# A change to a kernel

A Trainium2 kernel in raw Bass. Each change is traced through the code before it is run; then its result is given, and at the end why.

## The inputs

From the reference program:

~~~python
kernel_name = 'mk_seq_postln_d1_jaxref_r8_4d3ddc'
~~~

The reference program's inputs, by name, type and shape:

~~~text
L0_attn_x: float32 [16, 512, 128]
L0_attn_Wq: float32 [128, 128]
L0_attn_Wk: float32 [128, 128]
L0_attn_Wv: float32 [128, 128]
L0_attn_Wo: float32 [128, 128]
L0_attn_bo: float32 [128]
L0_ffn_gamma: float32 [128]
L0_ffn_beta: float32 [128]
L0_ffn_Wg: float32 [8, 128]
L0_ffn_W1: float32 [8, 128, 512]
L0_ffn_b1: float32 [8, 512]
L0_ffn_W2: float32 [8, 512, 128]
L0_ffn_b2: float32 [8, 128]
~~~

## The kernel

This version passes the check below. Parts that the changes do not touch are left out, as marked.

~~~python
from contextlib import ExitStack
import concourse.bass as bass
from concourse import mybir
F32 = mybir.dt.float32
F32R = mybir.dt.float32r
BF16 = mybir.dt.bfloat16
I32 = mybir.dt.int32
ALU = mybir.AluOpType
ACT = mybir.ActivationFunctionType
AX = mybir.AxisListType
P = 128
HD = 8
# ... lines 13 to 16 left out
class At:
    def __init__(self, value, parity, loop):
        self.value, self.parity, self.loop = value, parity % 2, loop
    def plus(self, k):
        return At(self.value + k, self.parity + k, self.loop)
    def exists(self, n):
        return self.loop or 0 <= self.value < n
# ... lines 24 to 27 left out
def need(eng, sem, per, b, n, passed=None):
    if b.loop or b.value * per + n > 0:
        if passed is None:
            eng.wait_ge(sem, b.value * per + n)
        else:
            wait_apart(eng, passed, sem, b.value * per + n)
def build_program(nc, x, wq, wk, wv, wo, bo, gamma, beta, wg, w1, b1, w2, b2, out):
    NB, S, D = x.shape
    E, _, F = w1.shape
    NH = D // HD
    QB = S // P
    FC = F // P
# ... lines 40 to 43 left out
    REG = [n + P for n in SEG]
    BASE = [0, E * REG[0] + E * P]
    TILES = [n * TOPK // P + E for n in SEG]
    TILE0 = [0, TILES[0]]
    NT = sum(TILES)
    PAIRS = 3 * NH - 5
    SCALE = float(HD) ** -0.5
    GH = 4
    UNITS = 3 * NH // 2
    AUNITS = 3 * NH // 2
# ... lines 54 to 59 stand in the diff
    rows_d = nc.dram_tensor("rows_d", (BASE[1] + E * REG[1] + E * P, ROW), F32, kind="Internal").ap()
    y_d = nc.dram_tensor("y_d", (T * TOPK, D), F32, kind="Internal").ap()
    qk_d = nc.dram_tensor("qk_d", (2, 2, 2, P, S), F32, kind="Internal").ap()
    w1_d = nc.dram_tensor("w1_d", (E, P, F), F32, kind="Internal").ap()
    w2_d = nc.dram_tensor("w2_d", (E, F, D), F32, kind="Internal").ap()
    att_d = nc.dram_tensor("att_d", (16, HD, NH, S // 16), F32, kind="Internal").ap()
    x2_d = nc.dram_tensor("x2_d", (NB, P, QB * D), F32, kind="Internal").ap()
    with ExitStack() as ctx:
        def sb(name, shape, dt=F32):
            return ctx.enter_context(nc.sbuf_tensor(name, shape, dt))
# ... lines 70 to 72 left out
        def sem(name):
            if name not in sems:
                sems[name] = ctx.enter_context(nc.semaphore(name))
            return sems[name]
        kside = sb("kside", [P, 2, 2, NH // GH, S], F32R)
# ... lines 78 to 111 left out
        halfneg = sb("halfneg", [P, QB])
        lg = sb("lg", [P, QB, E])
        rt = sb("rt", [P, 12, QB, E])
# ... lines 115 to 120 left out
        tile_i = sb("tile_i", [P, NT], I32)
        tile_f = sb("tile_f", [P, NT])
        used_i = sb("used_i", [P, 2, E], I32)
        spare_ones = sb("spare_ones", [P, 2])
# ... lines 125 to 134 stand in the diff
        xs = sb("xs", [P, RING, ROW])
        values_of = [vpad[:, k].rearrange("p b h c -> p (b h c)") for k in range(2)]
        ht = values_of[0].rearrange("p (r c n) -> p r c n", r=4, c=FC)
        ys = values_of[1][:, 0:RING * D].rearrange("p (r d) -> p r d", r=RING)
        xst = values_of[1][:, RING * D:RING * D + 4 * P].rearrange("p (r n) -> p r n", r=4)
        zrow = sb("zrow", [P, ROW])
        plan = sb("plan", [1, 3, NT])
        plan_i = sb("plan_i", [1, 2, NT], I32)
        cnt = sb("cnt", [1, 2, 6, E])
        cnt_i = sb("cnt_i", [1, 2, 3, E], I32)
        flat = probs[:, :, :].rearrange("p r n -> p (r n)")
        y_t = flat[:, 0:8 * S].rearrange("p (r n) -> p r n", r=4)
        x2_t = flat[:, 8 * S:12 * S].rearrange("p (r n) -> p r n", r=4)
# ... lines 148 to 154 stand in the diff
        ps_v = pb("ps_v", [P, 512])
        ps_m = pb("ps_m", [P, 512])
        QSTART = [0, P, 2 * P, 3 * P]
        def of_unit(m, u):
# ... lines 159 to 184 left out
        def iterations(eng, body, first=-1):
            for i in range(first, NB + 3):
# ... lines 187 to 190 left out
        def segment(n):
            return 0 if n < TILE0[1] else 1
        def expert_steps(i, h):
            if i.loop or i.value < NB or (i.value == NB and h < 5):
# ... lines 195 to 205 stand in the diff
            return t.unsqueeze(1).broadcast_to([P, *shape, t.shape[-1]])
        def along(t, n):
            return t.unsqueeze(len(t.shape)).broadcast_to([*t.shape, n])
# ... lines 209 to 230 left out
        def place_side(sp, b, what, hl):
            name = "qk"[what]
            need(sp, sem(f"{name}_stored{hl}"), 16, b, 16, sem("sp_passed"))
            for part in range(3):
                if ((0, 0, 1), (0, 1, 0))[what][part] != hl:
                    continue
                of = qk_d[b.parity, what, hl].rearrange("(g e y) n -> e y g n", e=2, y=2 * HD)
                for e in range(2):
                    row = 2 * part + e
                    to = kside[row:P:RSTEP, b.parity, e] if what else qside[b.parity][row:P:RSTEP]
                    sp.dma_start(to.bitcast(F32), of[e]).then_inc(sem(name + "_placed"), 16)
        def body_sp(sp, i):
            nxt, prev, ahead = i.plus(1), i.plus(-1), i.plus(2)
            if ahead.exists(NB):
                need(sp, sem("xbo_ready"), 1, i, 1, sem("sp_passed"))
                need(sp, ready("xT"), 1, i, 1, sem("sp_passed"))
                sp.dma_start(xin[:, ahead.parity], x_rows[bass.ds(ahead.value * S, S), :].rearrange(
                    "(i p) d -> p i d", p=P)).then_inc(sem(f"x_in{ahead.parity}"), 16)
            if nxt.exists(NB):
# ... lines 250 to 252 left out
                need(sp, sem("scores_ready"), UNITS, i, 0, sem("sp_passed"))
                if i.exists(NB):
                    need(sp, sem("max_scores"), AUNITS, i, 1, sem("sp_passed"))
                first = not i.loop and i.value < 0
                if i.loop or i.value > 0:
                    sp.dma_start(qside[nxt.parity][SPARE:P:MSTEP, :, :].bitcast(F32),
                                 kside[SPARE + 1:P:MSTEP, nxt.parity, 0].bitcast(F32)).then_inc(sem("q_cleared"), 16)
# ... lines 260 to 262 left out
                if not first:
# ... lines 264 to 266 left out
                if not first:
                    place_side(sp, nxt, 0, 0)
                    place_side(sp, nxt, 0, 1)
            if i.loop or i.value < NB:
                store_x2(sp, prev.plus(-1))
                store_attention(sp, prev)
                load_attention(sp, prev)
        def store_x2(sp, b):
# ... lines 275 to 277 left out
            sp.dma_start(x2_d[bass.ds(b.value, 1)].rearrange("a p n -> (a p) n"),
# ... lines 279 to 295 left out
        def _(sp):
# ... lines 297 to 310 left out
                    sp.dma_start(rows_d[row:row + P, :], zrow[:, :]).then_inc(sem("pad_tiles"), 16)
            sp.dma_start(w1_d, w1).then_inc(sem("experts_out"), 16)
            sp.dma_start(w2_d, w2).then_inc(sem("experts_out"), 16)
# ... lines 314 to 322 stand in the diff
                else:
                    for side in "qk":
                        for hl in range(2):
                            sp.wait_ge(sem(f"{side}_stored{hl}"), 16 * NB)
                    for e in range(E):
                        sp.wait_ge(sem("scores_ready"), UNITS * (NB - 1) + E + 5 + e)
                        sp.dma_start(w2_s[:, e], w2_d[e].rearrange("(c p) d -> p c d", p=P)).then_inc(
                            sem("experts_in"), 16)
            def pad_ends(k):
                sp.wait_ge(sem("ends_ready"), k + 1)
                for e in range(E):
                    row = sp.value_load(cnt_i[0:1, k, 2, e:e + 1], min_val=BASE[k],
                                        max_val=BASE[k] + E * REG[k] - P)
                    sp.dma_start(rows_d[bass.ds(row, P), :], zrow[:, :]).then_inc(sem("pad_tiles"), 16)
            def load_tile(m):
                if m >= NT:
                    return
                k = segment(m)
                if m == TILE0[k]:
                    sp.wait_ge(sem("plan_ready"), k + 1)
                    sp.wait_ge(sem("rows_sent"), 16 * TOPK * QB * FIRST[k + 1])
                    sp.wait_ge(sem("pad_tiles"), 16 * (2 * E + E * (k + 1)))
                if m >= RING:
# ... lines 346 to 352 stand in the diff
                body_sp(sp, i)
                if not i.loop and i.value == NB - 1:
                    load_experts(1)
                    pad_ends(0)
                    for m in range(AHEAD):
                        load_tile(m)
                if not i.loop and i.value >= NB:
                    for h in range(NH):
                        if h == 5:
                            store_x2(sp, i.plus(-2))
                        if h == 8:
                            store_attention(sp, i.plus(-1))
                        if h == 11:
                            load_attention(sp, i.plus(-1))
                        if h == 9 and i.value == NB + 2:
                            pad_ends(1)
                        for n in expert_steps(i, h):
                            load_tile(n + AHEAD)
            iterations(sp, body, first=0)
            def load_last(b):
                if b in (0, FIRST[1]):
                    tiles = TILE0[1] if b == 0 else NT
# ... lines 375 to 382 left out
            def store_last(b):
                sp.wait_ge(sem("o_ready"), b + 1)
                sp.dma_start(out_rows[b * S:(b + 1) * S, :].rearrange("(i p) d -> p i d", p=P),
                             o_t[:, b % 4]).then_inc(sem(f"stored{b % 4}"), 16)
            for n in STEPS:
                load_tile(n + AHEAD)
# ... lines 389 to 395 stand in the diff
                if b is not None and b + 4 < FIRST[1]:
                    load_last(b + 4)
                if n == NT + 1:
# ... lines 399 to 403 left out
        def _(pool):
# ... lines 405 to 417 left out
            pool.memset(halfneg[:], -0.5)
# ... lines 419 to 437 left out
            for k in range(2):
                pool.iota(used_i[:, k], pattern=[[REG[k], E]], base=BASE[k], channel_multiplier=0)
                pool.iota(tile_i[:, TILE0[k]:TILE0[k] + TILES[k]], pattern=[[1, TILES[k]]], base=0,
# ... lines 441 to 452 left out
            def body(i):
                nxt, prev, rb, late = i.plus(1), i.plus(-1), i.plus(-2), i.plus(-3)
                for h in range(NH):
                    if i.exists(NB):
                        need(pool, sem("exp_done"), UNITS, i, 3 * (h // 2) + 2 + h % 2, sem("pool_passed"))
# ... lines 458 to 461 left out
                    if rb.exists(NB) and 7 <= h <= 9:
                        make_rows(pool, rb, h - 7)
                    if late.exists(NB) and 6 <= h <= 13:
# ... lines 465 to 469 left out
                        pool.indirect_dma_start(
                            rows_d, bass.IndirectOffsetOnAxis(ap=slot[:, late.parity, k, q:q + 1], axis=0),
                            xn[:, late.parity, q, k, :], None).then_inc(sem("rows_sent"), 16)
                    if nxt.exists(NB) and h == 15:
# ... lines 474 to 477 left out
                        pool.tensor_tensor(xbo[:, nxt.parity], xin[:, nxt.parity], across(bo_b[:], QB),
                                           ALU.add).then_inc(sem("xbo_ready"), 1)
# ... lines 480 to 482 left out
                    if rb.exists(NB):
                        if h == 3:
                            need(pool, sem("xc_ready"), 1, rb, 0, sem("pool_passed"))
                            rstd(pool, rb, 1)
                        if h == 4:
# ... lines 488 to 494 stand in the diff
                pool.wait_ge(sem("ys_ready"), n + 1)
                pool.indirect_dma_start(
                    y_d, bass.IndirectOffsetOnAxis(ap=xs[:, n % RING, D:D + 1].bitcast(I32), axis=0),
                    ys[:, n % RING, :], None, bounds_check=T * TOPK - 1,
                    oob_is_err=False).then_inc(sem(f"sent{n % RING}"), 16)
            def rstd(pool, b, which):
                need(pool, sem(f"var{which}"), 1, b, 1, sem("pool_passed"))
                v, r, s, t, n, m = (rs[:, which, k, :] for k in range(6))
                pool.tensor_scalar(n, mv[:, which, :, 0], -1.0, None, ALU.mult)
                for k, step in enumerate((
                        lambda: pool.tensor_scalar(v, mv[:, which, :, 1], EPS, None, ALU.add),
                        lambda: pool.tensor_tensor(r, v, halfneg[:], ALU.pow),
                        lambda: pool.tensor_tensor(s, r, r, ALU.mult),
                        lambda: pool.tensor_tensor(s, s, v, ALU.mult),
                        lambda: pool.tensor_scalar(s, s, -0.5, 1.5, ALU.mult, ALU.add),
                        lambda: pool.tensor_tensor(t, r, s, ALU.mult),
                        lambda: pool.tensor_tensor(m, n, t, ALU.mult))):
# ... lines 512 to 514 left out
            def make_rows(pool, b, part):
                if part == 0:
                    need(pool, sem("xc_ready"), 1, b, 1, sem("pool_passed"))
                    pool.tensor_tensor(xc[:], xc[:], across(gam_b[:], QB), ALU.mult).then_inc(sem("xn_steps"), 1)
                if part == 1:
                    need(pool, ready("nT"), 1, b.plus(-1), 0, sem("pool_passed"))
                    pool.tensor_copy(xn[:, b.parity, :, :, D].bitcast(I32), dest[:]).then_inc(sem("xn_steps"), 1)
                    need(pool, sem("xn_steps"), 4, b, 2, sem("pool_passed"))
                    pool.tensor_tensor(xn[:, b.parity, :, 0, 0:D], xc[:], across(bet_b[:], QB),
                                       ALU.add).then_inc(sem("xn_steps"), 1)
                    pool.tensor_scalar(dest[:], dest[:], float(TOPK * S), None, ALU.add).then_inc(sem("xn_steps"), 1)
                if part == 2:
                    need(pool, sem("xn_steps"), 4, b, 4, sem("pool_passed"))
# ... lines 528 to 556 stand in the diff
            def body(i):
                nxt, prev, rb = i.plus(1), i.plus(-1), i.plus(-2)
                for h in range(NH):
                    if h == 4 and prev.exists(NB):
# ... lines 561 to 563 left out
                    for u in range(3):
                        if i.exists(NB):
                            if h % 4 == 0 and u == 0:
                                need(act, sem("pv_done"), 4, i, h // 4 - 1)
                            part = {(0, 0): 0, (0, 2): 1, (1, 1): 2}.get((h % 2, u))
                            if part is not None:
                                need(act, sem("scores_ready"), UNITS, i, 3 * (h // 2) + part + 1)
                                nc.scalar.activation(of_unit(h // 2, part),
                                                     ring[:, 2 * part % 3, :, (0, P, P)[part]:S],
                                                     ACT.Exp, scale=SCALE).then_inc(sem("exp_done"), 1)
                        if u != 1 and h in (0, 1) and rb.exists(NB):
                            if h == 0 and u == 0:
                                need(act, sem("x2_ready"), 1, rb, 0)
                            normalize(rb, 0, 2 * h + u // 2, x1, ysum, "x1_ready")
                        if u != 1 and h in (5, 6) and rb.exists(NB):
                            if h == 5 and u == 0:
                                need(act, sem("xn_ready"), 1, rb, 0)
                            normalize(rb, 1, 2 * (h - 5) + u // 2, xc, x1, "xc_ready")
                        if u == 1:
                            middle(act, h, i, nxt, prev, rb)
# ... lines 584 to 594 left out
            def copy_v(act, b):
                need(act, ready("v"), 1, b, 1)
                need(act, sem("pv_done"), 4, b.plus(-1), 0)
# ... lines 598 to 603 left out
            def normalize(b, which, q, dst, src, done):
                if q == 0:
                    need(act, sem(f"rstd{which}"), 7, b, 7)
                ins = nc.scalar.activation(dst[:, q, :], src[:, q, :], ACT.Identity,
                                           bias=rs[:, which, 5, q:q + 1], scale=rs[:, which, 3, q:q + 1])
# ... lines 609 to 614 left out
            def middle(act, h, i, nxt, prev, rb):
# ... lines 616 to 633 left out
                        nc.scalar.activation(khl[:, 0], ps_m[:], ACT.Copy).then_inc(sem("k_high"), 1)
                if rb.exists(NB):
                    if h == 10:
                        need(act, ready("nT"), 1, rb, 1)
# ... lines 638 to 646 stand in the diff
                    if h == 7:
                        need(act, ready("aT"), 1, prev, 1)
                        need(act, sem("att_stored"), 16 * HD, prev, 0)
                        nc.scalar.activation(attt[:].rearrange("p (r o) -> p o r", r=16),
                                             ps_m[:].rearrange("p (o r) -> p o r", r=16),
                                             ACT.Copy).then_inc(freed("aT"), 1)
            def hidden(n):
                if n >= NT:
# ... lines 655 to 658 left out
                if n == TILE0[segment(n)]:
                    act.wait_ge(sem("plan_ready"), segment(n) + 1)
                e = act.value_load(plan_i[0:1, 1, n:n + 1], min_val=0, max_val=E - 1)
                act.wait_ge(sem("h_ready"), n + 1)
                if n >= 4:
                    act.wait_ge(sem("y_ready"), n - 3)
                for c in range(FC):
                    ins = nc.scalar.activation(ht[:, n % 4, c, :], ps_a[:, n % 4, c * P:(c + 1) * P],
                                               ACT.Gelu_apprx_tanh,
                                               bias=b1_s[:, bass.ds(e, 1), c:c + 1].rearrange("p a b -> p (a b)"))
                ins.then_inc(sem("ht_ready"), 1)
            iterations(act, body)
# ... lines 671 to 688 stand in the diff
        def _(pe):
            turn = {}
            def misc(i, name, off, place):
                b = i.plus(off)
                if not b.exists(NB):
                    return
                at = IN_TURN.index((name, off, place))
                for back in range(1, len(IN_TURN)):
                    n2, off2, place2 = IN_TURN[(at - back) % len(IN_TURN)]
                    b2_ = i.plus(off2 - (1 if at - back < 0 else 0))
# ... lines 699 to 701 left out
                if not i.loop and i.value >= NB and (name, i.value) in (("uT", NB), ("nT", NB + 1)):
                    pe.wait_ge(sem("route"), ROUTE * (i.value - 3) + 14)
# ... lines 704 to 750 left out
            def spare(i, mb, h):
                b = i.plus(-2 if h == LG_STEP else -3)
                if h not in (LG_STEP, RK_STEP) or not b.exists(NB):
                    return
                if not mb.exists(NB):
                    pe.wait_ge(sem("max_taken"), AUNITS * NB)
                    need(pe, sem("exp_done"), UNITS, i if i.exists(NB) else At(NB - 1, NB - 1, False),
                         3 * h // 2 + 1 if i.exists(NB) else UNITS)
                if not i.loop and i.value >= NB:
# ... lines 760 to 763 left out
                    elif h == RK_STEP:
                        pe.wait_ge(freed("lg"), b.value + 1)
                if h == LG_STEP:
                    need(pe, freed("nT"), 1, b, 1)
                    need(pe, sem("route"), ROUTE, b.plus(-1), 14)
# ... lines 769 to 772 left out
                    ins.then_inc(ready("lg"), 1)
                    return
                need(pe, sem("route"), ROUTE, b, 12)
# ... lines 776 to 778 left out
                for s in range(QB):
                    ins = pe.matmul(in_spare[:, (s + 1) * E:].rearrange("p (a e) -> p a e", e=E), onesb[:],
                                    across(onehot[:, s, :], QB - s), start=False, stop=(s == QB - 1))
# ... lines 782 to 784 left out
            def half_of(h):
                return slice(HALF * (h % 2), HALF * (h % 2 + 1))
            def scores(i, m, u):
# ... lines 788 to 792 left out
                mb = i if n < 14 else i.plus(1)
                if mb.exists(NB):
                    need(pe, sem("max_taken"), AUNITS, mb, (n + 11) if n < 14 else n - 13)
                else:
                    need(pe, sem("exp_done"), UNITS, i, n - 2)
                    if n == 3 * LG_STEP // 2 + 3:
                        need(pe, freed("lg"), 1, i.plus(-2), 1)
                for kb, q0, c0 in (((0, 0, 0),), ((1, P, P),), ((2, 2 * P, P), (3, 3 * P, 3 * P)))[u]:
                    for half in range(2):
                        rows = half_of(half)
                        ins = pe.matmul(ring[:, 2 * n % 3, half, c0:c0 + S - q0],
                                        kside[rows, i.parity, e, g, kb * P:(kb + 1) * P],
                                        qside[i.parity][rows, g, q0:S], start=True, stop=True)
                ins.then_inc(sem("scores_ready"), 1)
            def maxima(b, n, i, h):
# ... lines 808 to 818 left out
                sb_ = i if r else i.plus(-1)
                if sb_.exists(NB):
                    need(pe, sem("exp_done"), UNITS, sb_, r if r else UNITS)
# ... lines 822 to 827 left out
                for qb, nk, c0 in blocks:
                    for half in range(2):
                        rows = half_of(half)
                        pe.matmul(ring[:, (2 * n + 1) % 3, half, c0:c0 + nk],
                                  qside[b.parity][rows, g, qb * P:(qb + 1) * P],
                                  kside[rows, b.parity, e, g, 0:nk], start=(c0 == 0), stop=False)
                for c in range(2):
                    at = HALF * (1 - c)
                    for half in range(2):
                        rows = half_of(half)
                        to = ring[:, (2 * n + 1) % 3, half, :]
# ... lines 839 to 866 left out
            def body(i):
                for h in range(NH):
                    mb, mg = (i, h // 4 + 2) if h < 8 else (i.plus(1), h // 4 - 2)
# ... lines 870 to 881 left out
                    if h % 4:
                        vb, vg = (i, h // 4 - 1) if h >= 4 else (i.plus(-1), 3)
                        values(vb, vg, ((0,), (1,), (3, 2))[h % 4 - 1])
                    for n in expert_steps(i, h)[1:]:
                        tile(n)
            def first_tiles():
                pe.wait_ge(sem("weights_in"), 16 * WEIGHTS)
# ... lines 889 to 895 stand in the diff
                turn_tile(1)
            def turn_tile(n):
                pe.wait_ge(sem(f"tile_in{n % RING}"), 16 * (n // RING + 1))
                if n == ONE_BANK + 1:
                    pe.wait_ge(sem("route"), ROUTE * (NB - 1) + 14)
                if n >= 1:
                    pe.wait_ge(sem("xst_ready"), n if n <= ONE_BANK else n - 1)
                pe.transpose(turn_bank(n)[:, 0:P], xs[:, n % RING, 0:D], ident[:]).then_inc(
# ... lines 904 to 914 stand in the diff
                if n == TILE0[segment(n)]:
                    pe.wait_ge(sem("plan_ready"), segment(n) + 1)
                e = pe.value_load(plan_i[0:1, 1, n:n + 1], min_val=0, max_val=E - 1)
                pe.wait_ge(sem("ht_ready"), n + 1)
                if n == 1:
                    pe.wait_ge(sem("b1_ready"), 1)
                if n >= 2:
                    pe.wait_ge(sem("ys_ready"), n - 1)
                for c in range(FC):
                    ins = pe.matmul(ps_s[:, n % 2, 0:D], ht[:, n % 4, c, :],
                                    w2_s[:, bass.ds(e, 1), c, :].rearrange("p a d -> p (a d)"),
                                    start=(c == 0), stop=(c == FC - 1))
                ins.then_inc(sem("y_ready"), 1)
            def tile(n):
                if n < NT:
# ... lines 930 to 937 stand in the diff
        @block.vector
        def _(dve):
            dve.wait_ge(sem("ident_ready"), 1)
            def fill_kside(par):
                for e in range(2):
                    ins = nc.vector.tensor_copy(kside[:, par, e].rearrange("p g n -> p (g n)"),
# ... lines 944 to 946 left out
            for e in range(2):
                nc.vector.tensor_reduce(spare_ones[:, e:e + 1], of[:, e], AX.XY, ALU.add).then_inc(
# ... lines 949 to 951 left out
            def maximum(b, n, part):
# ... lines 953 to 955 left out
                qb, nk, c0 = (((3, S, 0),), ((2, 3 * P, 0),), ((1, 2 * P, 2 * P), (0, P, 0)))[n % 3][part]
                s = 2 * (n // 3 % 2)
                ins = nc.vector.tensor_reduce(
                    negmax[:, n // 6 % 2, qb, s:s + 2], ring[:, (2 * n + 1) % 3, :, c0:c0 + nk], AX.X, ALU.max,
                    negate=True)
                if n % 3 < 2 or part == 1:
# ... lines 962 to 964 left out
            def split_max(b, g, low):
# ... lines 966 to 971 left out
                else:
                    need(dve, sem("max_split"), 8, b, 2 * g + 1)
                    nc.vector.tensor_tensor(mhl_of(1), negmax[:, g % 2].rearrange("p q (e f) -> p q e f", e=2),
                                            mhl_of(0).bitcast(F32), ALU.subtract).then_inc(sem("max_split"), 1)
# ... lines 976 to 981 left out
            def low_part(b, side, name, high, stage):
                need(dve, sem(high), 1, b, 1)
                nc.vector.tensor_tensor(side[:, 1], ps_m[:], side[:, 0].bitcast(F32),
                                        ALU.subtract).then_inc(freed(stage), 1)
            def divide(b, k, second):
                of = ps_m[:].rearrange("p (q a c) -> p q a c", q=QB, c=16)
                if not second:
                    need(dve, ready("uT"), 2, b, k + 1)
                    nc.vector.reciprocal(urec[:], of[:, :, :, 8]).then_inc(sem("recip"), 1)
                else:
                    need(dve, sem("recip"), 2, b, k + 1)
                    need(dve, ready("aT"), 1, b, 0)
                    nc.vector.tensor_tensor(att[:, :, 64 * k:64 * k + 64].rearrange("p q (a d) -> p q a d", d=HD),
                                            of[:, :, :, 0:HD], along(urec[:], HD), ALU.mult).then_inc(freed("uT"), 1)
# ... lines 996 to 1001 left out
                for q in range(QB):
                    ins = nc.vector.bn_aggr(mv[:, which, q, :], stats[:, which, q, :])
                ins.then_inc(sem(f"var{which}"), 1)
# ... lines 1005 to 1016 stand in the diff
                lambda b: [V.scalar_tensor_tensor(out=rest, in0=m1, scalar=NEG, in1=lg[:], op0=ALU.mult,
# ... lines 1018 to 1024 stand in the diff
                lambda b: [V.tensor_tensor(onehot[:, 0:QB, :], m1, m2, ALU.add)],
                lambda b: [V.tensor_tensor(place, spare_of(b, 3)[:, 0:QB * E].rearrange("p (q e) -> p q e", e=E),
                                           across(used[:], QB), ALU.add)],
                lambda b: [V.tensor_tensor(used[:], spare_of(b, 3)[:, QB * E:], used[:], ALU.add)],
                lambda b: [V.tensor_tensor(p1, m1, place, ALU.mult), V.tensor_tensor(p2, m2, place, ALU.mult)],
                lambda b: [V.tensor_reduce(z, ex, AX.X, ALU.add)],
                lambda b: [V.scalar_tensor_tensor(out=z, in0=z, scalar=1e-9, in1=e2, op0=ALU.mult, op1=ALU.add)],
                lambda b: [V.tensor_scalar(z, z, 1.0, None, ALU.add)],
                lambda b: [V.reciprocal(g(b, 0), z)],
                lambda b: [V.tensor_tensor(g(b, 1), e2, g(b, 0), ALU.mult)],
# ... lines 1035 to 1048 stand in the diff
                if n == 15:
                    need(dve, sem("gate_exp"), 2, b, 1)
                if n == 16:
# ... lines 1052 to 1058 stand in the diff
                need(dve, sem("route"), ROUTE, b, 15)
                with nc.allow_low_precision(reason="row numbers, whole and under 2**24"):
                    V.tensor_reduce(slot[:, b.parity, 0], p1, AX.X, ALU.add)
                    V.tensor_reduce(slot[:, b.parity, 1], p2, AX.X, ALU.add).then_inc(sem("slot_ready"), 1)
            def body(i):
                nxt, prev, rb, late = i.plus(1), i.plus(-1), i.plus(-2), i.plus(-3)
                for h in range(NH):
                    mb, mg = (i, h // 4 + 2) if h < 8 else (i.plus(1), h // 4 - 2)
                    mu = 6 * mg + 3 * (h % 4 // 2)
                    gb, gg = ((i, 1), (i, 2), (i, 3), (nxt, 0))[h // 4]
                    for half in range(2):
                        at = 2 * h + half
                        if at in (2 * LG_STEP + 1, 2 * RK_STEP + 1) and mb.exists(NB):
                            need(dve, sem("max_scores"), AUNITS, mb, mu + 2)
                        if at == 2 * LG_STEP + 1 and rb.exists(NB):
                            need(dve, ready("lg"), 1, rb, 1)
                            V.tensor_copy(lg[:], spare_of(rb, 2)[:, 0:QB * E].rearrange(
                                "p (q e) -> p q e", e=E)).then_inc(freed("lg"), 1)
                        if at == 2 * RK_STEP + 1:
                            if not i.loop and late.value == FIRST[1]:
                                next_segment()
                            route(late, 12)
                            route(late, 13)
                        if h % 4 == 0 and not half:
                            split_max(gb, gg, False)
                        if h % 2 == 0:
                            maximum(mb, mu + half, 0)
                        else:
                            maximum(mb, mu + 2, half)
                        if h % 4 == 0 and not half:
                            split_max(gb, gg, True)
                        if h % 4 == 1 and not half:
                            copy_max(gb, gg)
                        if at >= 26:
                            route(rb, at - 26)
                        if at < 6:
                            route(late, 6 + at)
                        if at == 10:
                            route(late, 14)
                        if at == 11:
                            rows_of(late)
                        if 12 <= at < 17:
                            route(late, 3 + at)
# ... lines 1102 to 1108 left out
                        if prev.exists(NB):
# ... lines 1110 to 1112 left out
                            if at == 24:
                                need(dve, ready("wo"), 1, prev, 1)
                                need(dve, sem("xbo_ready"), 1, prev, 1)
                                V.tensor_tensor(ysum[:], ps_m[:].rearrange("p (q d) -> p q d", q=QB),
                                                xbo[:, prev.parity], ALU.add).then_inc(freed("wo"), 1)
# ... lines 1118 to 1122 left out
                        if rb.exists(NB):
                            if at == 4:
                                need(dve, sem("x1_ready"), 1, rb, 1)
                                statistics(rb, 1, x1)
                            if at == 5:
                                aggregate(rb, 1)
# ... lines 1129 to 1137 left out
                        for n in expert_steps(i, h)[half:half + 1]:
# ... lines 1139 to 1146 left out
            def next_segment():
                dve.wait_ge(sem("route"), ROUTE * FIRST[1])
# ... lines 1149 to 1151 left out
            def last_segment():
                dve.wait_ge(sem("route"), ROUTE * (NB - 1) + 14)
                link(V.tensor_copy(cnt[:, 1, 5], used[0:1, :]))
                V.tensor_copy(cnt_i[:, 1, 2], cnt[:, 1, 5]).then_inc(sem("ends_ready"), 1)
            def plan_part(k, part):
                c, whole, coef, ends, ones8, end = (cnt[:, k, n] for n in range(6))
                mine = slice(TILE0[k], TILE0[k] + TILES[k])
                expert, row, past = (plan[:, n, mine] for n in range(3))
                number = tile_f[0:1, mine]
                if part == 0:
                    V.memset(ones8, 1.0)
                    link(V.tensor_tensor(c, end, first_row[0:1, k], ALU.subtract))
                    link(V.tensor_scalar(c, c, float(P - 1), None, ALU.add))
# ... lines 1165 to 1167 left out
                    V.tensor_scalar(coef, whole, -float(P), float(REG[k]), ALU.mult, ALU.add)
                    link(V.tensor_tensor_scan(ends, ones8, whole, 0.0, ALU.mult, ALU.add))
                    V.memset(expert, 0.0)
                    link(V.tensor_scalar(row, number, float(P), float(BASE[k]), ALU.mult, ALU.add))
                elif part <= E:
                    e = part - 1
                    V.tensor_scalar(past, number, ends[:, e:e + 1], coef[:, e:e + 1], ALU.is_ge, ALU.mult)
                    link(V.scalar_tensor_tensor(out=expert, in0=number, scalar=ends[:, e:e + 1], in1=expert,
                                                op0=ALU.is_ge, op1=ALU.add))
                    link(V.tensor_tensor(row, row, past, ALU.add))
                else:
                    link(V.tensor_scalar(expert, expert, float(E - 1), None, ALU.min))
                    V.tensor_copy(plan_i[:, 0, mine], row)
# ... lines 1181 to 1203 stand in the diff
                    dve.wait_ge(sem("h_ready"), n - 3)
                V.tensor_copy(xst[:, n % 4, :], turn_bank(n)[:, 0:P]).then_inc(sem("xst_ready"), 1)
            def result(n):
                e = expert_of(n)
                dve.wait_ge(sem("y_ready"), n + 1)
                if n >= RING:
                    dve.wait_ge(sem(f"sent{n % RING}"), 16 * (n // RING))
                V.tensor_tensor(ys[:, n % RING, :], ps_s[:, n % 2, 0:D],
# ... lines 1212 to 1229 stand in the diff
                    dve.wait_ge(sem("z_half"), b + 1)
                yt = y_t[:, r].rearrange("p (q k d) -> p q k d", q=QB, k=TOPK)
                xt2 = x2_t[:, r].rearrange("p (q d) -> p q d", q=QB)
                for q in range(QB):
                    ins = V.scalar_tensor_tensor(out=z_t[:, r, q, :], in0=yt[:, q, k, :],
                                                 scalar=gates[:, b * QB + q, k:k + 1],
                                                 in1=z_t[:, r, q, :] if k else xt2[:, q, :],
                                                 op0=ALU.mult, op1=ALU.add)
# ... lines 1238 to 1243 left out
            def last_aggregate(b):
                dve.wait_ge(sem("zstats"), b + 1)
                for q in range(QB):
                    ins = V.bn_aggr(zmv[:, b % 4, q, :], zst[:, b % 4, q, :])
                ins.then_inc(sem("zvar"), 1)
# ... lines 1249 to 1254 stand in the diff
                for k in range(2):
                    b = last_stage(n, k)
                    if b is not None:
                        add_choice(b, k)
                b = last_stage(n, 2)
                if b is not None:
# ... lines 1261 to 1274 left out
~~~

## The check

Each version is built for the chip and then run in the instruction-level simulator with its race detector on. The run must end, and the outputs must be finite and agree with the reference within bounds. A version can fail by a data race, a semaphore race, a deadlock, NaN or inf, wrong values, a read of memory that it has not written, or a refusal by the build. The simulator fills memory that was never written with NaN and refuses most reads of bytes that still belong to an earlier tile.

## Change 1, to the kernel above

~~~diff
--- before.py
+++ after.py
@@ -54,6 +54,9 @@
     ROUTE = 20
     RING = 12
     WEIGHTS = 6
+    AHEAD = 8
+    LAG = 2
+    LATE = NB - 2
     assert (S, D, NH, QB, FC, E) == (512, 128, 16, 4, 4, 8) and NB % 2 == 0
     x_rows = x.rearrange("b s d -> (b s) d")
     out_rows = out.rearrange("b s d -> (b s) d")
@@ -125,10 +128,12 @@
         slot = sb("slot", [P, 2, TOPK, QB], I32)
         gates = sb("gates", [P, NB * QB, TOPK])
         dest_i = sb("dest_i", [P, QB, TOPK], I32)
+        late_diff = sb("late_diff", [P, NB - LATE, QB, E])
+        late_best = sb("late_best", [P, NB - LATE, QB])
+        late_z = sb("late_z", [P, NB - LATE, QB])
         dest = sb("dest", [P, QB, TOPK])
-        w1_s = kside[:, 0].bitcast(F32).rearrange("p a g n -> p (a g n)").rearrange("p (e f) -> p e f", e=E)
+        w1_t = kside[:, 0].bitcast(F32).rearrange("p a g n -> p (a g n)").rearrange("p (r f) -> p r f", r=AHEAD)
         w2_s = qarea[:, 4:12].bitcast(F32).rearrange("p r n -> p (r n)").rearrange("p (e c d) -> p e c d", e=E, c=FC)
-        w1_t = sb("w1_t", [P, 2, F])
         b1_s = sb("b1_s", [P, E, FC])
         b1_r = sb("b1_r", [E * FC, P])
         b2_b = xin[:, :, :, :].rearrange("p a q d -> p (a q) d")
@@ -148,7 +153,7 @@
         z_t, o_t = (flat[:, 4 * S * k:4 * S * (k + 1)].rearrange("p (r q d) -> p r q d", r=4, q=QB) for k in (3, 4))
         zst = sb("zst", [P, 4, QB, 6])
         zmv = sb("zmv", [P, 4, QB, 2])
-        zrs = sb("zrs", [P, 4, 6, QB])
+        zrs = sb("zrs", [P, 6, 4, QB])
         ring = pb("ring", [P, 3, 2, 512])
         ps_s = ring[:, 0]
         ps_a = ring[:, 1:3].rearrange("p a b n -> p (a b) n")
@@ -195,11 +200,14 @@
                 return ()
             n = 2 * ((i.value - NB) * NH + h - 5)
             return (n, n + 1)
-        LAST0, LAST_STEP, LAST_PARTS = TILE0[1] + 4, 3, 12
+        LAST0, LAST_STEP, LAST_PARTS = TILE0[1] + 4 + LAG, 3, 14
         STEPS = range(2 * PAIRS, LAST0 + LAST_STEP * NB + LAST_PARTS)
         def last_stage(n, part):
             b, rest = divmod(n - LAST0 - part, LAST_STEP)
             return b if rest == 0 and 0 <= b < NB else None
+        GROUPS = [(b, b + 1) for b in range(0, NB - 2, 2)] + [(NB - 2,), (NB - 1,)]
+        def group_of(b):
+            return min(b // 2, len(GROUPS) - 2) + (b == NB - 1)
         def times(r, n):
             return (n - r + RING - 1) // RING
         def across(t, *shape):
@@ -314,9 +322,6 @@
             def load_experts(part):
                 if part == 0:
                     sp.wait_ge(sem("experts_out"), 16 * 2)
-                    for e in range(E):
-                        sp.wait_ge(sem("scores_ready"), UNITS * (NB - 1) + e)
-                        sp.dma_start(w1_s[:, e], w1_d[e]).then_inc(sem("experts_in"), 16)
                     sp.wait_ge(sem("xbo_ready"), NB)
                     sp.wait_ge(ready("xT"), NB)
                     sp.dma_start(b2_b, b2.unsqueeze(0).broadcast_to([P, E, D])).then_inc(sem("experts_in"), 16)
@@ -346,7 +351,11 @@
                     sp.wait_ge(sem(f"sent{m % RING}"), 16 * (m // RING))
                 row = sp.value_load(plan_i[0:1, 0, m:m + 1], min_val=0, max_val=BASE[1] + E * REG[1] + E * P - P)
                 sp.dma_start(xs[:, m % RING, :], rows_d[bass.ds(row, P), :]).then_inc(sem(f"tile_in{m % RING}"), 16)
-            AHEAD = 8
+                e = sp.value_load(plan_i[0:1, 1, m:m + 1], min_val=0, max_val=E - 1)
+                if m >= AHEAD:
+                    sp.wait_ge(sem("h_ready"), m - AHEAD + 1)
+                sp.dma_start(w1_t[:, m % AHEAD, :], w1_d[bass.ds(e, 1)].rearrange("a p f -> (a p) f")).then_inc(
+                    sem(f"w1_in{m % AHEAD}"), 16)
             def body(i):
                 if not i.loop and i.value == NB - 1:
                     load_experts(0)
@@ -389,7 +398,7 @@
                 if n == LAST0 - 2:
                     for b in range(4):
                         load_last(b)
-                b = last_stage(n, 10)
+                b = last_stage(n, 12)
                 if b is not None:
                     store_last(b)
                 b = last_stage(n, 2)
@@ -488,7 +497,7 @@
                             need(pool, sem("x2_stored"), 16, rb, 0, sem("pool_passed"))
                             pool.tensor_scalar(x2[:], x1[:], 2.0, None, ALU.mult).then_inc(sem("x2_ready"), 1)
                     for n in expert_steps(i, h):
-                        send(n - 1)
+                        send(n - LAG)
             def send(n):
                 if not 0 <= n < NT:
                     return
@@ -528,29 +537,30 @@
                     pool.tensor_copy(xn[:, b.parity, :, 1, 0:D], xn[:, b.parity, :, 0, 0:D]).then_inc(
                         sem("xn_ready"), 1)
             iterations(pool, body)
-            def zrstd(b):
-                r = b % 4
-                pool.wait_ge(sem("zvar"), b + 1)
-                v, s, u, t, n, m = (zrs[:, r, k, :] for k in range(6))
-                if b >= 4:
-                    pool.wait_ge(sem("o_ready"), b - 3)
+            def zrstd(group):
+                r = slice(group[0] % 4, group[-1] % 4 + 1)
+                pool.wait_ge(sem("zvar"), group[-1] + 1)
+                v, s, u, t, n, m = (zrs[:, k, r, :] for k in range(6))
+                half = across(halfneg[:], len(group))
+                if group[-1] >= 4:
+                    pool.wait_ge(sem("o_ready"), group[-1] - 3)
                 pool.tensor_scalar(n, zmv[:, r, :, 0], -1.0, None, ALU.mult)
                 for k, step in enumerate((
                         lambda: pool.tensor_scalar(v, zmv[:, r, :, 1], EPS, None, ALU.add),
-                        lambda: pool.tensor_tensor(s, v, halfneg[:], ALU.pow),
+                        lambda: pool.tensor_tensor(s, v, half, ALU.pow),
                         lambda: pool.tensor_tensor(u, s, s, ALU.mult),
                         lambda: pool.tensor_tensor(u, u, v, ALU.mult),
                         lambda: pool.tensor_scalar(u, u, -0.5, 1.5, ALU.mult, ALU.add),
                         lambda: pool.tensor_tensor(t, s, u, ALU.mult),
                         lambda: pool.tensor_tensor(m, n, t, ALU.mult))):
                     if k:
-                        pool.wait_ge(sem("zrstd"), 7 * b + k)
+                        pool.wait_ge(sem("zrstd"), 7 * GROUPS.index(group) + k)
                     step().then_inc(sem("zrstd"), 1)
             for n in STEPS:
-                send(n - 1)
+                send(n - LAG)
                 b = last_stage(n, 4)
-                if b is not None:
-                    zrstd(b)
+                if b is not None and b == GROUPS[group_of(b)][-1]:
+                    zrstd(GROUPS[group_of(b)])
         @block.scalar
         def _(act):
             load_heads(act, wq_s, wq, "wq_in")
@@ -638,9 +648,10 @@
                         need(act, ready("lg"), 1, rb, 0)
                         nc.scalar.activation(xnt[:], ps_m[:], ACT.Copy).then_inc(freed("nT"), 1)
                     if h == 15:
-                        need(act, sem("route"), ROUTE, rb, 2)
-                        nc.scalar.activation(rt[:, 2], rt[:, 1], ACT.Exp).then_inc(sem("gate_exp"), 1)
-                if h == 3 and i.plus(-3).exists(NB):
+                        if rb.value < LATE:
+                            need(act, sem("route"), ROUTE, rb, 2)
+                            nc.scalar.activation(rt[:, 2], rt[:, 1], ACT.Exp).then_inc(sem("gate_exp"), 1)
+                if h == 3 and i.plus(-3).exists(LATE):
                     need(act, sem("route"), ROUTE, i.plus(-3), 8)
                     nc.scalar.activation(rv[:, 4], rv[:, 3], ACT.Exp).then_inc(sem("gate_exp"), 1)
                 if prev.exists(NB):
@@ -671,18 +682,24 @@
             def last_norm(b, part):
                 r = b % 4
                 if part == 0:
-                    act.wait_ge(sem("zrstd"), 7 * (b + 1))
+                    act.wait_ge(sem("zrstd"), 7 * (group_of(b) + 1))
                     if b >= 4:
                         act.wait_ge(sem(f"stored{r}"), 16 * (b // 4))
                 for q in (2 * part, 2 * part + 1):
                     ins = nc.scalar.activation(o_t[:, r, q, :], z_t[:, r, q, :], ACT.Identity,
-                                               bias=zrs[:, r, 5, q:q + 1], scale=zrs[:, r, 3, q:q + 1])
+                                               bias=zrs[:, 5, r, q:q + 1], scale=zrs[:, 3, r, q:q + 1])
                 if part == 1:
                     ins.then_inc(sem("o_ready"), 1)
+            def late_exponentials():
+                act.wait_ge(sem("route"), ROUTE * NB)
+                for t in (late_diff[:, :, :, :], late_best[:, :, :]):
+                    nc.scalar.activation(t, t, ACT.Exp).then_inc(sem("late_exp"), 1)
             for n in STEPS:
+                if n == NT:
+                    late_exponentials()
                 hidden(n)
                 for part in range(2):
-                    b = last_stage(n, 7 + part)
+                    b = last_stage(n, 9 + part)
                     if b is not None:
                         last_norm(b, part)
         @block.tensor
@@ -889,7 +906,7 @@
                 pe.wait_ge(sem("max_taken"), AUNITS * NB)
                 pe.wait_ge(sem("exp_done"), UNITS * NB)
                 pe.wait_ge(sem("u_copied"), 2 * NB)
-                pe.wait_ge(sem("experts_in"), 16 * (2 * E + 1))
+                pe.wait_ge(sem("experts_in"), 16 * (E + 1))
                 pe.transpose(ps_s[:, 1, 3 * P:3 * P + E * FC], b1_r[:, :], ident[0:E * FC, 0:E * FC]).then_inc(
                     sem("b1_turned"), 1)
                 turn_tile(0)
@@ -904,11 +921,11 @@
                     sem("tile_turned"), 1)
             def first_product(n):
                 pe.wait_ge(sem("xst_ready"), n + 1)
-                pe.wait_ge(sem("w1_ready"), n + 1)
+                pe.wait_ge(sem(f"w1_in{n % AHEAD}"), 16 * (n // AHEAD + 1))
                 if n >= 4:
                     pe.wait_ge(sem("ht_ready"), n - 3)
                 for c in range(FC):
-                    ins = pe.matmul(ps_a[:, n % 4, c * P:(c + 1) * P], w1_t[:, n % 2, c * P:(c + 1) * P],
+                    ins = pe.matmul(ps_a[:, n % 4, c * P:(c + 1) * P], w1_t[:, n % AHEAD, c * P:(c + 1) * P],
                                     xst[:, n % 4, :], start=True, stop=True)
                 ins.then_inc(sem("h_ready"), 1)
             def second_product(n):
@@ -930,8 +947,8 @@
                     first_product(n)
                 if n + 2 < NT:
                     turn_tile(n + 2)
-                if 0 < n <= NT:
-                    second_product(n - 1)
+                if LAG <= n < NT + LAG:
+                    second_product(n - LAG)
             iterations(pe, body)
             for n in STEPS:
                 tile(n)
@@ -1005,12 +1022,16 @@
             V = nc.vector
             best, d_best, z, e2, c1, v2, c2 = (rv[:, k] for k in (0, 3, 6, 4, 1, 2, 5))
             eq1, diff, ex, w1c, m1, rest, eq2, w2c, m2, place, p1, p2 = (rt[:, k] for k in range(12))
+            def diff_of(b):
+                return diff if b.value < LATE else late_diff[:, b.value - LATE]
+            def d_best_of(b):
+                return d_best if b.value < LATE else late_best[:, b.value - LATE]
             def g(b, k):
                 return gates[:, bass.ds(b.value * QB, QB), k]
             ROUTING = [
                 lambda b: [V.tensor_reduce(best, lg[:], AX.X, ALU.max)],
                 lambda b: [V.tensor_tensor(eq1, lg[:], along(best, E), ALU.is_equal),
-                           V.tensor_tensor(diff, lg[:], along(best, E), ALU.subtract)],
+                           V.tensor_tensor(diff_of(b), lg[:], along(best, E), ALU.subtract)],
                 lambda b: [V.tensor_tensor(w1c, eq1, wtab[:], ALU.mult)],
                 lambda b: [V.tensor_reduce(c1, w1c, AX.X, ALU.max)],
                 lambda b: [V.tensor_tensor(m1, wtab[:], along(c1, E), ALU.is_equal)],
@@ -1018,7 +1039,7 @@
                                                   op1=ALU.add)],
                 lambda b: [V.tensor_reduce(v2, rest, AX.X, ALU.max)],
                 lambda b: [V.tensor_tensor(eq2, rest, along(v2, E), ALU.is_equal),
-                           V.tensor_tensor(d_best, v2, best, ALU.subtract)],
+                           V.tensor_tensor(d_best_of(b), v2, best, ALU.subtract)],
                 lambda b: [V.tensor_tensor(w2c, eq2, wtab[:], ALU.mult)],
                 lambda b: [V.tensor_reduce(c2, w2c, AX.X, ALU.max)],
                 lambda b: [V.tensor_tensor(m2, wtab[:], along(c2, E), ALU.is_equal)],
@@ -1035,14 +1056,14 @@
             ]
             assert len(ROUTING) == ROUTE
             def route(b, n):
-                if not b.exists(NB):
+                if not b.exists(NB) or (n >= 15 and b.value >= LATE):
                     return
                 need(dve, sem("route"), ROUTE, b, n)
                 if n == 0:
                     need(dve, freed("lg"), 1, b, 1)
                     if not b.loop and b.value == 0:
                         dve.wait_ge(sem("zrow_ready"), 1)
-                if n == 1:
+                if n == 1 and b.value < LATE:
                     need(dve, sem("gate_exp"), 2, b, 0)
                 if n == 11:
                     need(dve, ready("rk"), 1, b, 0)
@@ -1052,7 +1073,21 @@
                     need(dve, sem("gate_exp"), 2, b, 2)
                 if n == 12:
                     need(dve, ready("rk"), 1, b, 1)
-                ROUTING[n](b)[-1].then_inc(sem("route"), 1)
+                ROUTING[n](b)[-1].then_inc(sem("route"), ROUTE - 14 if n == 14 and b.value >= LATE else 1)
+            def late_gates():
+                dve.wait_ge(sem("late_exp"), 2)
+                first, second = (gates[:, LATE * QB:NB * QB, k].rearrange("p (b q) -> p b q", q=QB) for k in range(2))
+                lz, le = late_z[:, :, :], late_best[:, :, :]
+                V.tensor_reduce(lz, late_diff[:, :, :, :], AX.X, ALU.add).then_inc(sem("late_steps"), 1)
+                dve.wait_ge(sem("late_steps"), 1)
+                V.scalar_tensor_tensor(out=lz, in0=lz, scalar=1e-9, in1=le, op0=ALU.mult, op1=ALU.add).then_inc(
+                    sem("late_steps"), 1)
+                dve.wait_ge(sem("late_steps"), 2)
+                V.tensor_scalar(lz, lz, 1.0, None, ALU.add).then_inc(sem("late_steps"), 1)
+                dve.wait_ge(sem("late_steps"), 3)
+                V.reciprocal(first, lz).then_inc(sem("late_steps"), 1)
+                dve.wait_ge(sem("late_steps"), 4)
+                V.tensor_tensor(second, le, first, ALU.mult).then_inc(sem("late_steps"), 1)
             def rows_of(b):
                 if not b.exists(NB):
                     return
@@ -1181,23 +1216,16 @@
                     V.tensor_copy(plan_i[:, 1, mine], expert).then_inc(sem("plan_ready"), 1)
             def first_tiles():
                 dve.wait_ge(sem("pv_done"), 4 * NB)
-                dve.wait_ge(sem("experts_in"), 16 * (2 * E + 1))
+                dve.wait_ge(sem("experts_in"), 16 * (E + 1))
                 dve.wait_ge(sem("b1_turned"), 1)
                 V.tensor_copy(b1_s[:].rearrange("p e c -> p (e c)"), ps_s[:, 1, 3 * P:3 * P + E * FC]).then_inc(
                     sem("b1_ready"), 1)
-                weights(0)
                 turned(0)
                 turned(1)
             def expert_of(n):
                 if n == TILE0[segment(n)]:
                     dve.wait_ge(sem("plan_ready"), segment(n) + 1)
                 return dve.value_load(plan_i[0:1, 1, n:n + 1], min_val=0, max_val=E - 1)
-            def weights(n):
-                e = expert_of(n)
-                if n >= 2:
-                    dve.wait_ge(sem("h_ready"), n - 1)
-                V.tensor_copy(w1_t[:, n % 2, :],
-                              w1_s[:, bass.ds(e, 1), :].rearrange("p a f -> p (a f)")).then_inc(sem("w1_ready"), 1)
             def turned(n):
                 dve.wait_ge(sem("tile_turned"), n + 1)
                 if n >= 4:
@@ -1212,18 +1240,18 @@
                                 b2_b[:, bass.ds(e, 1), :].rearrange("p a d -> p (a d)"),
                                 ALU.add).then_inc(sem("ys_ready"), 1)
             def tile(n):
-                if n + 1 < NT:
-                    weights(n + 1)
                 if n + 2 < NT:
                     turned(n + 2)
-                if 0 < n <= NT:
-                    result(n - 1)
+                if LAG <= n < NT + LAG:
+                    result(n - LAG)
             def add_choice(b, k):
                 r = b % 4
                 if k == 0:
                     dve.wait_ge(sem(f"y_in{r}"), 32 * (b // 4 + 1))
                     if b == 0:
                         dve.wait_ge(sem("route"), ROUTE * NB)
+                    if b == LATE:
+                        dve.wait_ge(sem("late_steps"), 5)
                     if b >= 4:
                         dve.wait_ge(sem("o_ready"), b - 3)
                 else:
@@ -1249,6 +1277,8 @@
             iterations(dve, body)
             for n in STEPS:
                 tile(n)
+                if n == NT + LAG:
+                    late_gates()
                 b = last_stage(n, 3)
                 if b is not None:
                     last_aggregate(b)
~~~

### Trace

1. The hunks in order.
- Constants AHEAD=8, LAG=2, LATE=NB-2.
- New SBUF late_diff, late_best, late_z. w1_s and the old w1_t go, and w1_t becomes eight slots over kside[:, 0].
- zrs becomes [P,6,4,QB].
- LAST0 is 2 later, LAST_PARTS is 14, GROUPS and group_of are added.
- SP: w1 preload removed, one w1 DMA per tile with semaphores w1_in0..7, store at stage 12.
- Pool: send(n-LAG), zrstd per group.
- ACT: gate exponentials only below LATE, late_exponentials, norm at stages 9 and 10.
- PE: experts_in target E+1, w1_in wait, second_product(n-LAG).
- DVE: diff_of, d_best_of, route cut at 14 for late blocks, late_gates, weights() removed, result(n-LAG).

2. Shape of w1_t. kside[:, 0] holds 2*4*512 = 4096 floats, which is 8 slots of F = 512. The old w1_s covered the same bytes with the same bitcast, and the read is still fp32 from SBUF. Growth is 256+32+32 bytes against 4096 removed, so space is no issue.

3. Who still uses kside[:, 0] when slot 0 is filled? The old guard `scores_ready, UNITS*(NB-1)+e` is gone. load_tile(0) runs after `load_experts(1)`, whose last wait is `UNITS*(NB-1)+E+5+e` = 24(NB-1)+20. NB is even, so block NB-1 uses parity 1 and parity 0 ends with block NB-2. The Trainium skill's TensorE page says matmuls complete in program order, so the later count covers those reads. No side is placed for block NB. The new guard is stronger than the old one.

4. w1 slots. Tile 8 waits `h_ready >= 1`, tile 20 waits 13, tile m waits m-7, which is first_product(m-8) complete, the last reader of slot m%8. PE waits `w1_in{n%8} >= 16*(n//8+1)`: 16 for n=0, 32 for n=8. Two DMAs on one semaphore are never in flight together, because the second follows a product that waited for the first. w1_d is written before `experts_out` 32 is passed. The expert index comes from plan_i after `plan_ready`, waited at each segment's first tile.

5. Count of experts_in: b2_b is 1 and w2_s is 8, so 9*16 = 16*(E+1). Both waiters use it. The removed weights(0) also held DVE's plan_ready wait; result(n) calls expert_of(n), which waits at tiles 0 and TILE0[1].

6. Does the new SP wait close a cycle? At step n SP loads n+8 and waits for first_product(n). That needs xst n, w1 n (issued at step n-8) and `ht_ready >= n-3`. hidden(n-4) needs y_ready n-7, the product of tile n-8, done at PE step n-6. xs reuse needs send(n-4) at Pool step n-2, which needs result(n-4) at DVE step n-2. All lie before step n. In iterations at or beyond NB, SP does its h=5, 8 and 11 work before that h's loads, and the previous h's loads need only the previous h's PE tiles. PE's slots for the attention products are left out, but DVE takes "wo" at h=12, after SP's h=11.

7. LAG through the rings. second_product(n) at step n+2 waits `ys_ready >= n-1`, so ps_s[n%2] was read by result(n-2) at DVE step n. `ht[:, n%4]` is rewritten after y_ready n-3, product n-4, at PE step n-2. ps_a[n%4] is rewritten after ht_ready n-3. The b1 columns in ps_s bank 1 are guarded by `if n == 1`. Hand-over at step 86: the iterations stop after handling 83, and STEPS begins with 84. Tile NT-1 gets its second product, result and send at step NT+1, inside `LAG <= n < NT + LAG`.

8. Routing counts. ROUTING index 14 is p1, p2. A late block makes 14 single increments and then 6, giving 20. Waits at +8, +12, +14 and rows_of's +15 are met, the last only after p2. Block NB-1 starts at 20(NB-1). gate_exp is 2 per block below LATE; ACT's h=15 is guarded and h=3 uses exists(LATE). DVE's n=1 wait is skipped only where late_diff is the target. A compute increment of 6: the Trainium skill's overview says compute semaphores go by 1. Is 6 refused? The printed code gives no other example, and DMA increments by 16 show only that larger updates exist for DMAs. This stays a residual risk.

9. Do the `b.value >= LATE` tests meet a loop register? They lack the `b.loop` guard used elsewhere. `iterations` begins `for i in range(first, NB + 3)`, which covers every iteration in Python; its remaining lines are left out. Nothing printed builds an At with loop true, so values appear to be plain integers.

10. Late gates. ACT at n==NT waits route 20*NB, then exponentiates late_diff and late_best in place; each was written as an incrementing instruction on DVE. DVE waits late_exp 2, then chains late_steps 1 to 5. Reduce gives [P,2,4], and the gate slices are [P,2,4] with step TOPK. The formula matches entries 15 to 19: sum, 1e-9 times plus e2, plus 1, reciprocal, product. Do they arrive before use? add_choice(LATE,0) is at TILE0[1]+6+3(NB-2), late_gates at NT+2. SEG is left out. With NB=16 and 12 blocks in segment 0, TILE0[1]=104, NT=144: 152 against 146. NT=144 also lies in STEPS, 86 to 171.

11. Groups. For NB=16: pairs (0,1)..(12,13), then (14,), (15,). group_of(14)=min(7,7)=7 and group_of(15)=8. Slot slices are 0:2, 2:4, then 2:3 and 3:4, never wrapping. zrstd counts 7*index+k; last_norm waits 7*(group+1). zrs[:,5] is m and zrs[:,3] is t, as the new bias and scale read. across(halfneg) is [P,len,4], equal to v. Pool touches SBUF only.

12. Reuse under grouping. A group overwrites zrs after o_ready group[-1]-3, covering both older blocks. zmv[b%4] is rewritten after add_choice(b+4) saw o_ready b+1, which follows the whole group. Timing relative to an even b: aggregate of b+1 at +6, Pool at +7, norms at +9 and +10, store at +12, add(b+4) at +12. stored(b-4) is issued at +0 of b. The last store is at LAST0+3NB+9, below +14.

13. Tail loads. At NT+1 SP loads segment 1 blocks; the lines are left out. Send of tile NT-1 is at Pool step NT+1, from DVE's tile() that precedes add_choice in that step. Block 12's add is at 110+36 = 146, against 145. The stores the norms need, up to block F-9 = 3, are at 110+9+12 = 131, before 145. No cycle for these figures.

14. Weighing. No certain fault was found. Residual risks are the increment of 6, the unguarded value tests, and tail sizes resting on left-out SEG. The riskiest new access is the w1 DMA into kside[:, 0], closed by `sp.wait_ge(sem("h_ready"), m - AHEAD + 1)` and load_experts(1)'s scores_ready waits. The forecast is a pass.

Verdict before the run: it passes the check (chance of passing: 84 in 100).

### Result

The version passed the check. It also gave the right result on a Trainium2 chip.

## Why change 1 passed

A near version deadlocked:

~~~text
DeadlockException: Deadlock detected!
simulate(): machine quiescent with 5 timeline(s) still parked — deadlock:
  Core 0: DVE waits for SP, SP waits for PL, PL waits for DVE.
  Core 0: DVE is stuck at I-35939 (EventSemaphore, just before kernel.py:1262): y_in0 (Sem169) is 96 and must be >= 128. SP I-5447 (DMACopy, kernel.py:389) would add 16, but comes 1 instruction after I-5446, where SP is stuck; 1 more instruction would add to it.
  Core 0: SP is stuck at I-5446 (EventSemaphore, just before kernel.py:389): sent11 (Sem168) is 176 and must be >= 192. PL I-7859 (DMACopy, kernel.py:505) would add 16, but comes 1 instruction after I-7858, where PL is stuck.
[cut]
~~~

From that version to this one:

~~~diff
--- before.py
+++ after.py
@@ -201,5 +201,5 @@
             n = 2 * ((i.value - NB) * NH + h - 5)
             return (n, n + 1)
-        LAST0, LAST_STEP, LAST_PARTS = TILE0[1] + 4, 3, 14
+        LAST0, LAST_STEP, LAST_PARTS = TILE0[1] + 4 + LAG, 3, 14
         STEPS = range(2 * PAIRS, LAST0 + LAST_STEP * NB + LAST_PARTS)
         def last_stage(n, part):
~~~

The place most easily broken is the tail load of the second segment. `result(n - LAG)` and `send(n - LAG)` now run a step later than before, so the last tile's rows leave later. `LAST0 ... = TILE0[1] + 4 + LAG` moves the final blocks by `LAG`, which is two steps.

The near version kept `TILE0[1] + 4` with LAG 2. Its `sent11` stood at 176 and needed 192, the twelfth send of slot 11, tile 143. `y_in0` at 96 needing 128 is `add_choice(12, 0)`. The sizes NB=16 and 12 first blocks are likely; they fit the message and give TILE0[1]=104 and NT=144.

That add then fell at step 108+36=144, while `result(143)` runs at step 145. DVE waited for SP's y load, SP for Pool's send, and Pool, likely at `pool.wait_ge(sem("ys_ready"), n + 1)`, for DVE's later result.

Now the add falls at 110+36=146. In step 145 DVE has already issued `result(143)`, so Pool can send and SP can load. The rule comes from the code: on one in-order queue, the wait for a load must stand behind the instruction that the load depends on. The message shows the cycle.

The trace in hindsight. The forecast was right. Step 13 decided it: block 12's add at 146 against the last send at 145, which is the margin the near version lacked.

Step 7 holds when "the iterations stop after handling 83, and STEPS begins with 84" is read as the lagged tiles. At i=NB+2, h=15, `expert_steps` returns 84 and 85, so step 85 handles tile 83 in `second_product(n - LAG)`, and STEPS begins at 2*43=86 with tile 84.

Steps 10 and 13 rested on a guessed SEG and left-out load lines; the near message fits those figures. The result settles the doubt of step 8, since an increment of 6 is accepted, and that of step 9, since the `b.value` tests do no harm.

To carry over. When a pipeline stage is delayed by a lag, recount for the last tile of each segment that the consumer's wait on the same engine comes after the delayed instruction that the awaited load depends on.
